# A change to a kernel

A Trainium2 kernel in Tile for eight cores. Each change is traced through the code before it is run; then its result is given, and at the end why.

## The inputs

From the reference program:

~~~python
kernel_name = 'mk_sandwich_d1_jaxref_r8_5503b9'
~~~

The reference program's inputs, by name, type and shape, before any split over the cores:

~~~text
L0_attn_inputs: bfloat16 [1, 2048, 512]
L0_attn_conv_w: bfloat16 [3, 512, 384]
L0_attn_conv_b: bfloat16 [384]
L0_attn_wq: bfloat16 [128, 16, 64]
L0_attn_bq: bfloat16 [16, 64]
L0_attn_wk: bfloat16 [128, 16, 64]
L0_attn_bk: bfloat16 [16, 64]
L0_attn_wv: bfloat16 [128, 16, 64]
L0_attn_bv: bfloat16 [16, 64]
L0_attn_wo: bfloat16 [16, 64, 128]
L0_attn_bo: bfloat16 [128]
L0_attn_proj_w: bfloat16 [128, 512]
L0_attn_proj_b: bfloat16 [512]
L0_ffn_W: bfloat16 [512, 512]
L0_ffn_b: bfloat16 [512]
L0_ffn_A: bfloat16 [8, 16, 512]
L0_ffn_B: bfloat16 [8, 512, 16]
L0_ffn_router_W: bfloat16 [8, 512]
L0_ffn_router_b: bfloat16 [8]
~~~

## The kernel

This version passes the check below.

~~~python
import numpy as np
import concourse.bass as bass
import concourse.tile as tile
from concourse import mybir
from concourse.libnrt import PhysicalAddress, get_dma_mask_from_physical, logical_to_physical_core_id
BF = mybir.dt.bfloat16
F32 = mybir.dt.float32
ALU = mybir.AluOpType
ACT = mybir.ActivationFunctionType
AX = mybir.AxisListType
N_CORES = 8
L, DM, W, H, DH = 2048, 512, 128, 16, 64
TOK = L // N_CORES
NEG = -8.0e9
EPS = 1e-5
RT = DM ** -0.5
Q_START, Q_END = 107, L - 1
GROUPS = [list(range(N_CORES))]
def input_shard_spec():
    return {"L0_attn_inputs": (None, ("core_a", "core_b", "hbm"), None)}
def route(arm):
    rank = arm.logical % N_CORES
    first = arm.logical - rank
    me = arm.pa.phys
    to = []
    for r in range(N_CORES):
        ph = logical_to_physical_core_id(first + r, arm.node_id_4, trn_type="TRN2")
        pa = PhysicalAddress.from_phys(ph)
        to.append((pa.rid, pa.pnc, get_dma_mask_from_physical(me, ph), get_dma_mask_from_physical(ph, me)))
    return rank, to
def kernel(tc, ins, outs):
    nc = tc.nc
    out = outs[0]
    x_d = ins["L0_attn_inputs"]
    tab = np.zeros((N_CORES, 128, 18), np.float32)
    for r in range(N_CORES):
        for t in range(2):
            g = r * TOK + t * 128 + np.arange(128)
            tab[r, :, t] = ((g >= Q_START) & (g < Q_END)).astype(np.float32)
        if r > 0:
            tab[r, :, 2 + r - 1] = 1.0
        if r < N_CORES - 1:
            tab[r, :, 10 + r + 1] = 1.0
    tab_d = nc.inline_tensor(tab, name="masktab")
    ET = mybir.EngineType
    with (
        tc.sbuf_pool(name="sb", bufs=1) as sb,
        tc.sbuf_pool(name="wk", bufs=2) as wk,
        tc.sbuf_pool(name="pp", bufs=4) as ppool,
        tc.psum_pool(name="psc", bufs=4) as psc,
        tc.psum_pool(name="pso", bufs=2) as pso,
        tc.psum_pool(name="psm", bufs=2) as psm,
        tc.manual_schedule(engines={ET.PE, ET.DVE, ET.Activation, ET.Pool}),
    ):
        ident = sb.tile([128, 128], BF, name="ident")
        nc.gpsimd.memset(ident[:], 0.0)
        nc.gpsimd.affine_select(out=ident[:], in_=ident[:], compare_op=ALU.not_equal, fill=1.0,
                                base=0, pattern=[[-1, 128]], channel_multiplier=1)
        xt = sb.tile([128, 2, DM], BF, name="xt")
        nc.sync.dma_start(out=xt[:, 0, :], in_=x_d[0, 0:128, :])
        nc.scalar.dma_start(out=xt[:, 1, :], in_=x_d[0, 128:256, :])
        cw = sb.tile([128, 3, 4, 3 * W], BF, name="cw")
        cwv = ins["L0_attn_conv_w"].rearrange("k (c p) o -> p k c o", p=128)
        for k in (1, 0, 2):
            nc.sync.dma_start(out=cw[:, k], in_=cwv[:, k])
        pid = nc.sync.partition_id()
        mt = sb.tile([128, 18], F32, name="mt")
        nc.sync.dma_start(out=mt[:], in_=tab_d[bass.ds(pid, 1), :, :].rearrange("o p c -> (o p) c"))
        rows = sb.tile([20, 128], BF, name="rows")
        nc.gpsimd.dma_start(out=rows[0:3, :], in_=ins["L0_attn_conv_b"].rearrange("(r c) -> r c", c=128))
        nc.gpsimd.dma_start(out=rows[3:11, :], in_=ins["L0_attn_bq"].rearrange("(j h) e -> j (h e)", h=2))
        nc.gpsimd.dma_start(out=rows[11:19, :], in_=ins["L0_attn_bk"].rearrange("(j h) e -> j (h e)", h=2))
        nc.gpsimd.dma_start(out=rows[19:20, :], in_=ins["L0_attn_bo"].rearrange("(r c) -> r c", c=128))
        wq = sb.tile([128, H * DH], BF, name="wq")
        wk_ = sb.tile([128, H * DH], BF, name="wk_")
        wv = sb.tile([128, H * DH], BF, name="wv")
        nc.gpsimd.dma_start(out=wq[:], in_=ins["L0_attn_wq"].rearrange("w h e -> w (h e)"))
        pw = sb.tile([128, DM], BF, name="pw")
        brow = sb.tile([10, DM], BF, name="brow")
        wo = sb.tile([128, 8, W], BF, name="wo")
        bvT = sb.tile([128, 8], BF, name="bvT")
        wf = sb.tile([128, 4, DM], BF, name="wf")
        bfm = sb.tile([128, 8, 4, 16], BF, name="bfm")
        af = sb.tile([128, DM], BF, name="af")
        rb = sb.tile([128, 8], BF, name="rb")
        def late_loads():
            nc.scalar.dma_start(out=wk_[:], in_=ins["L0_attn_wk"].rearrange("w h e -> w (h e)"))
            nc.scalar.dma_start(out=wv[:], in_=ins["L0_attn_wv"].rearrange("w h e -> w (h e)"))
            nc.scalar.dma_start(out=wo[:].rearrange("p (g i) d -> p g (i d)", g=2),
                                in_=ins["L0_attn_wo"].rearrange("(g a) e d -> g (a e d)", g=2).rearrange("g (p f) -> p g f", p=128))
            nc.scalar.dma_start(out=wf[:], in_=ins["L0_ffn_W"].rearrange("(c p) d -> p c d", p=128))
        def later_loads():
            nc.gpsimd.dma_start(out=pw[:], in_=ins["L0_attn_proj_w"][:, :])
            nc.gpsimd.dma_start(out=brow[0:1, :], in_=ins["L0_attn_proj_b"].rearrange("(r c) -> r c", r=1))
            nc.gpsimd.dma_start(out=brow[1:2, :], in_=ins["L0_ffn_b"].rearrange("(r c) -> r c", r=1))
            nc.gpsimd.dma_start(out=brow[2:10, :], in_=ins["L0_ffn_router_W"][:, :])
            nc.gpsimd.dma_start(out=bfm[:].rearrange("p e c r -> p e (c r)"), in_=ins["L0_ffn_B"].rearrange("e (p c) r -> p e (c r)", c=4))
            nc.gpsimd.dma_start(out=bvT[:].rearrange("p (g i) -> p g i", g=2),
                                in_=ins["L0_attn_bv"].rearrange("(g a) e -> g (a e)", g=2).rearrange("g (p i) -> p g i", p=128))
            nc.gpsimd.dma_start(out=af[:], in_=ins["L0_ffn_A"].rearrange("e r d -> (e r) d"))
            nc.gpsimd.dma_start(out=rb[:], in_=ins["L0_ffn_router_b"].rearrange("(r c) -> r c", r=1).to_broadcast([128, 8]))
        warm = sb.tile([128, 512], BF, name="warm")
        nc.vector.memset(warm[:], 0.0)
        mhalf = sb.tile([128, 1], F32, name="mhalf")
        nc.vector.memset(mhalf[:], -0.5)
        mcol = sb.tile([128, 1], BF, name="mcol")
        nc.vector.memset(mcol[:], -1.0 / DM)
        junk = sb.tile([128, 6, DM], BF, name="junk")
        nc.scalar.activation(junk[0:1, 0, 0:1], mhalf[0:1, :], ACT.Exp)
        negmax = [sb.tile([128, 128], BF, name=f"negmax{u}") for u in range(4)]
        for u in range(4):
            nc.vector.memset(negmax[u][:], 0.0)
        def spin(n, pool=pso, tag="o", into=None):
            wps = pool.tile([128, 256], F32, name="wps", tag=tag)[:] if into is None else into
            for _ in range(n):
                nc.tensor.matmul(wps, warm[:, 0:128], warm[:, 0:256], start=True, stop=True)
        spin(18)
        def rstd(var, n, name, eng=None):
            r = sb.tile([n, 1], F32, name=name)
            ve = sb.tile([n, 1], F32, name=name + "v")
            (eng or nc.gpsimd).tensor_scalar_add(ve[:], var, EPS)
            nc.gpsimd.tensor_tensor(r[:], ve[:], mhalf[0:n, :], op=ALU.pow)
            return r
        xnT = sb.tile([128, 4, TOK + 2], BF, name="xnT")
        nmean, mvs, rs, vxs = [], [], [], []
        for t in range(2):
            st = wk.tile([128, 6], F32, name="st")
            nc.vector.bn_stats(st[:], xt[:, t, :])
            mv = sb.tile([128, 2], F32, name=f"mv{t}")
            nc.vector.bn_aggr(mv[:], st[:])
            mvs.append(mv)
            ve = sb.tile([128, 1], F32, name=f"ve{t}")
            vxs.append(ve)
            nc.vector.tensor_scalar_add(ve[:], mv[:, 1:2], EPS)
            r = sb.tile([128, 1], F32, name=f"r1{t}")
            nc.gpsimd.tensor_tensor(r[:], ve[:], mhalf[:], op=ALU.pow)
            rs.append(r)
        pwc = sb.tile([128, DM], BF, name="pwc")
        browc = sb.tile([10, DM], BF, name="browc")
        fold = sb.tile([128, 2, 384], F32, name="fold")
        pms = sb.tile([128, 1], F32, name="pms")
        bms = sb.tile([10, 1], F32, name="bms")
        cent = ((pw, pwc, pms, 128, 2), (brow, browc, bms, 10, 3))
        def proj_fold():
            for src, dst, m, n, k in cent:
                nc.gpsimd.tensor_tensor(fold[0:n, k - 2, 0:256], src[:, 0:256], src[:, 256:512], op=ALU.add)
                nc.gpsimd.tensor_tensor(fold[0:n, k - 2, 256:384], fold[0:n, k - 2, 0:128], fold[0:n, k - 2, 128:256], op=ALU.add)
        def proj_sum(w):
            src, dst, m, n, k = cent[w]
            nc.scalar.activation(junk[0:n, k, 0:128], fold[0:n, k - 2, 256:384], ACT.Identity, scale=-1.0 / DM, accum_out=m[:])
        def proj_centre(w):
            src, dst, m, n, k = cent[w]
            nc.vector.tensor_scalar_add(dst[:], src[:], m[:])
        for t in range(2):
            xn = wk.tile([128, DM], BF, name="xn")
            nc.vector.tensor_scalar(xn[:], xt[:, t, :], mvs[t][:, 0:1], rs[t][:], op0=ALU.subtract, op1=ALU.mult)
            tp = psm.tile([128, 4, 128], BF, name="tp", tag="misc")
            for c in range(4):
                nc.tensor.transpose(tp[:, c, :], xn[:, c * 128:(c + 1) * 128], ident[:])
            if t == 0:
                nc.scalar.copy(xnT[:, :, 1:129], tp[:])
            else:
                nc.vector.tensor_copy(xnT[:, :, 129:257], tp[:])
        cps = [psc.tile([128, TOK], F32, name=f"cps{o}", tag="sc") for o in range(3)]
        def conv(k, t, o, first=False, last=False):
            for c in range(4):
                nc.tensor.matmul(cps[o][:, t * 128:(t + 1) * 128], cw[:, k, c, o * W:(o + 1) * W],
                                 xnT[:, c, k + t * 128:k + t * 128 + 128], start=first and c == 0, stop=last and c == 3)
        for o in range(3):
            conv(1, 0, o, first=True)
        for k, t in ((1, 1), (0, 1), (2, 0)):
            for o in range(3):
                conv(k, t, o)
        bnd = sb.tile([128, 4, 2], BF, name="bnd")
        nc.scalar.copy(bnd[:, :, 0:1], xnT[:, :, 256:257])
        nc.scalar.copy(bnd[:, :, 1:2], xnT[:, :, 1:2])
        late_loads()
        bnds = sb.tile([128, 8, 4, 2], BF, name="bnds")
        with tc.collective(replica_groups=GROUPS, shared_outs=[bnds[:]], sems=1) as cb:
            cb.remote_dma_broadcast_einops(bnds[:].rearrange("p r c s -> p r (c s)"), bnd[:].rearrange("p c s -> p (c s)"),
                                           remote_sem=cb.sems[0], repeat="R p f -> S p R f")
            cb.wait_inc(cb.sems[0], 16, acquire=[bnds[:]])
            bsel = sb.tile([128, 4, 2, 8], BF, name="bsel")
            nc.vector.tensor_tensor(bsel[:], bnds[:].rearrange("p r c s -> p c s r"),
                                    mt[:, 2:18].rearrange("p (o s r) -> p o s r", o=1, s=2).to_broadcast([128, 4, 2, 8]), op=ALU.mult)
            with nc.allow_low_precision("one of eight terms is nonzero"):
                for i in range(2):
                    nc.vector.tensor_reduce(xnT[:, :, i * (TOK + 1):i * (TOK + 1) + 1], bsel[:, :, i:i + 1, :], axis=AX.X, op=ALU.add)
        cmask = sb.tile([128, 1, 128], BF, name="cmask")
        nc.gpsimd.memset(cmask[:], 0.0)
        nc.gpsimd.affine_select(out=cmask[:], in_=cmask[:], compare_op=ALU.is_ge, fill=NEG,
                                base=0, pattern=[[0, 1], [-1, 128]], channel_multiplier=1)
        cmaskT = sb.tile([128, 1, 128], BF, name="cmaskT")
        nc.gpsimd.memset(cmaskT[:], 0.0)
        nc.gpsimd.affine_select(out=cmaskT[:], in_=cmaskT[:], compare_op=ALU.is_ge, fill=NEG,
                                base=0, pattern=[[0, 1], [1, 128]], channel_multiplier=-1)
        later_loads()
        for t in range(2):
            nm = sb.tile([128, 1], F32, name=f"nmean{t}")
            nc.gpsimd.tensor_scalar_mul(nm[:], mvs[t][:, 0:1], -1.0)
            nmean.append(nm)
        cols = sb.tile([128, 20], F32, name="cols")
        tpb = psm.tile([128, 20], BF, name="tpb", tag="misc")
        nc.tensor.transpose(tpb[:], rows[:], ident[0:20, 0:20])
        nc.vector.tensor_copy(cols[:], tpb[:])
        qT, kT, vT = [sb.tile([128, TOK], BF, name=f"qkv{o}") for o in range(3)]
        for o in range(3):
            conv(0, 0, o)
            conv(2, 1, o, last=True)
        nc.vector.tensor_scalar_add(qT[:], cps[0][:], cols[:, 0:1])
        nc.scalar.activation(kT[:], cps[1][:], ACT.Identity, bias=cols[:, 1:2])
        nc.vector.tensor_scalar_add(vT[:], cps[2][:], cols[:, 2:3])
        qh = sb.tile([128, 8, TOK], BF, name="qh")
        kh = sb.tile([128, 8, TOK], BF, name="kh")
        vh = sb.tile([128, 2, H, DH + 1], BF, name="vh")
        nc.gpsimd.memset(vh[:, :, :, DH:DH + 1], 1.0)
        hps = {}
        def heads(i, pool, tag):
            for w, wt, xT in (("k", wk_, kT), ("q", wq, qT)):
                ps = hps[w, i] = pool.tile([128, 2, TOK], F32, name="h" + w, tag=tag)
                for d in range(2):
                    j = 2 * i + d
                    nc.tensor.matmul(ps[:, d, :], wt[:, j * 128:(j + 1) * 128], xT[:], start=True, stop=True)
        def q_evac(i):
            nc.vector.tensor_tensor(qh[:, 2 * i:2 * i + 2, :], hps["q", i][:],
                                    cols[:, 3 + 2 * i:5 + 2 * i].unsqueeze(2).to_broadcast([128, 2, TOK]), op=ALU.add)
        def k_evac(i, eng):
            if eng is nc.vector:
                nc.vector.tensor_tensor(kh[:, 2 * i:2 * i + 2, :], hps["k", i][:],
                                        cols[:, 11 + 2 * i:13 + 2 * i].unsqueeze(2).to_broadcast([128, 2, TOK]), op=ALU.add)
            else:
                for d in range(2):
                    j = 2 * i + d
                    nc.scalar.activation(kh[:, j, :], hps["k", i][:, d, :], ACT.Identity, bias=cols[:, 11 + j:12 + j])
        vps = {}
        def vheads(b, n, pool, tag, w):
            ps = vps[b, n] = pool.tile([128, w], F32, name="vps", tag=tag)
            nc.tensor.matmul(ps[:], vT[:, b * 128:(b + 1) * 128], wv[:, n * w:(n + 1) * w], start=True, stop=True)
        def v_evac(b, n, w):
            hn = w // DH
            nc.scalar.copy(vh[:, b, n * hn:n * hn + hn, 0:DH], vps[b, n][:].rearrange("p (h e) -> p h e", e=DH))
        oT = sb.tile([128, 8, TOK], BF, name="oT")
        onat = [sb.tile([128, 8, 2, 64], BF, name=f"onat{b}") for b in range(2)]
        nmTs = [sb.tile([128, 128], BF, name=f"nmT{u}") for u in range(4)]
        sc_t, nm_t, st_t, o_t, pts = {}, {}, {}, {}, {}
        def mask(u, par, pool=psc, tag="sc"):
            t = pool.tile([128, 4, 128], F32, name=f"s{par}", tag=tag)
            sc_t.setdefault(u, []).append(t)
            nc.tensor.matmul(t[:], ident[:], cmask[:, 0:1, :].to_broadcast([128, 4, 128]), start=True, stop=False)
        def scores(u):
            b, g = divmod(u, 2)
            bs = slice(b * 128, (b + 1) * 128)
            s2 = sc_t[u]
            for i in range(4):
                for par in range(2):
                    hs = slice(par * 64, par * 64 + 64)
                    j = g * 4 + i
                    nc.tensor.matmul(s2[par][:, i, :], qh[hs, j, bs], kh[hs, j, bs], start=False, stop=(i == 3))
        def rowmax(u, par):
            nc.vector.tensor_reduce(negmax[u][:, par * 64:par * 64 + 4], sc_t[u][par][:], axis=AX.X, op=ALU.max, negate=True)
        def maxT(u):
            tpm = nm_t[u] = psm.tile([128, 128], BF, name="tpm", tag="misc")
            nc.tensor.transpose(tpm[:], negmax[u][:], ident[:])
        def max_evac(u):
            nc.vector.tensor_copy(nmTs[u][:], nm_t[u][:])
        def T_alloc(u):
            st_t[u] = [psc.tile([128, 4, 128], F32, name=f"t{par}", tag="sc") for par in range(2)]
        masked = set()
        def maskT(u, par):
            masked.add(u)
            nc.tensor.matmul(st_t[u][par][:], ident[:], cmaskT[:].to_broadcast([128, 4, 128]), start=True, stop=False)
        def scoresT(u):
            b, g = divmod(u, 2)
            bs = slice(b * 128, (b + 1) * 128)
            s2 = st_t[u]
            for i in range(4):
                for par in range(2):
                    hs = slice(par * 64, par * 64 + 64)
                    j = g * 4 + i
                    nc.tensor.matmul(s2[par][:, i, :], kh[hs, j, bs], qh[hs, j, bs], start=u not in masked, stop=False)
                    nc.tensor.matmul(s2[par][:, i, :], ident[hs, par * 64 + i:par * 64 + i + 1].to_broadcast([64, 128]), nmTs[u][hs, :],
                                     start=False, stop=u not in masked or i == 3)
        def expsel(u):
            for par in range(2):
                p = ppool.tile([128, 4, 128], BF, name="p")
                nc.scalar.activation(p[:], st_t[u][par][:], ACT.Exp, scale=0.125)
                if u not in masked:
                    nc.gpsimd.affine_select(out=p[:], in_=p[:], compare_op=ALU.is_ge, fill=0.0,
                                            base=0, pattern=[[0, 4], [1, 128]], channel_multiplier=-1)
                pts[u, par] = p
        recs = {}
        def pv(u, pars=(0, 1), pool=pso, tag="o"):
            b, g = divmod(u, 2)
            for par in pars:
                p = pts[u, par]
                o = pool.tile([128, 4, 65], F32, name="o", tag=tag)
                for i in range(4):
                    h = 2 * (g * 4 + i) + par
                    nc.tensor.matmul(o[:, i, :], p[:, i, :], vh[:, b, h, :], start=True, stop=True)
                o_t[u, par] = o
        def rec(u, pars=(0, 1)):
            for par in pars:
                r = recs[u, par] = sb.tile([128, 4], F32, name=f"rec{u}{par}")
                nc.vector.reciprocal(r[:], o_t[u, par][:, :, 64])
        def norm(u, pars=(0, 1)):
            b, g = divmod(u, 2)
            for par in pars:
                nc.vector.tensor_tensor(onat[b][:, g * 4:g * 4 + 4, par, :], o_t[u, par][:, :, 0:64],
                                        recs[u, par][:].unsqueeze(2).to_broadcast([128, 4, 64]), op=ALU.mult)
        to_t = {}
        def outT(u):
            b, g = divmod(u, 2)
            bs = slice(b * 128, (b + 1) * 128)
            tpo = psm.tile([128, 4, 128], BF, name="tpo", tag="misc")
            for i in range(4):
                nc.tensor.transpose(tpo[:, i, :], onat[b][:, g * 4:g * 4 + 4].rearrange("p j a (c i) -> p i (j a c)", i=4)[:, i, :], ident[:])
            to_t[u] = tpo
        def out_evac(u, eng):
            b, g = divmod(u, 2)
            (nc.scalar.copy if eng is nc.scalar else eng.tensor_copy)(oT[:, g * 4:g * 4 + 4, b * 128:(b + 1) * 128], to_t[u][:])
        fmn = sb.tile([128, 5], F32, name="fmn")
        wfT = sb.tile([128, 5, DM], BF, name="wfT")
        bfp = sb.tile([128, 4, 128], BF, name="bfp")
        def wsrc(dc, oc):
            return wf[:, oc, dc * 128:(dc + 1) * 128] if dc < 4 else bfp[:, oc, :]
        def ffn_means(dcs):
            if 0 in dcs:
                tw_t["mean"] = psm.tile([128, 5], F32, name="wmean", tag="misc")
            ps = tw_t["mean"]
            for dc in dcs:
                for oc in range(4):
                    nc.tensor.matmul(ps[:, dc:dc + 1], wsrc(dc, oc), mcol[:], start=(dc == 0 and oc == 0), stop=(dc == 4 and oc == 3))
        def means_evac():
            nc.scalar.copy(fmn[:], tw_t["mean"][:])
        bo2 = sb.tile([128, 1], F32, name="bo2")
        def bo_prep():
            bops = psm.tile([128, 1], F32, name="bops", tag="misc")
            for j in range(8):
                nc.tensor.matmul(bops[:], wo[:, j, :], bvT[:, j:j + 1], start=(j == 0), stop=(j == 7))
            tw_t["bo"] = bops
        def bo_evac():
            nc.vector.tensor_tensor(bo2[:], tw_t["bo"][:], cols[:, 19:20], op=ALU.add)
        tw_t = {}
        def ffn_T(dc):
            tp = tw_t[dc] = psm.tile([128, 4, 128], BF, name="tpw", tag="misc")
            for oc in range(4):
                nc.tensor.transpose(tp[:, oc, :], wsrc(dc, oc), ident[:])
        def ffn_evac(dc, eng):
            tp = tw_t[dc]
            dst = wfT[:, dc, :].rearrange("p (a b) -> p a b", a=4) if dc < 4 else wfT[:, dc, :].rearrange("p (b a) -> p a b", a=4)
            if eng is nc.scalar:
                nc.scalar.activation(dst, tp[:], ACT.Identity, bias=fmn[:, dc:dc + 1])
            else:
                nc.vector.tensor_scalar_add(dst, tp[:], fmn[:, dc:dc + 1])
        afT = sb.tile([128, 4, 128], BF, name="afT")
        rT = sb.tile([128, 4, 8], BF, name="rT")
        def a_T():
            tp = to_t["a"] = psc.tile([128, 4, 128], BF, name="tpa", tag="sc")
            for dc in range(4):
                nc.tensor.transpose(tp[:, dc, :], af[:, dc * 128:(dc + 1) * 128], ident[:])
        def aT_evac(eng):
            tp = to_t["a"]
            (nc.scalar.copy if eng is nc.scalar else eng.tensor_copy)(afT[:], tp[:])
        def r_T():
            tp = psm.tile([128, 4, 10], BF, name="tpr", tag="misc")
            for c in range(4):
                nc.tensor.transpose(tp[:, c, :], browc[:, c * 128:(c + 1) * 128], ident[0:10, 0:10])
            to_t["r"] = tp
        def rT_evac():
            nc.scalar.copy(rT[:], to_t["r"][:, :, 2:10])
        x1 = sb.tile([128, 2, DM], F32, name="x1")
        xn2T = sb.tile([128, 4, TOK], BF, name="xn2T")
        xn2s = [sb.tile([128, DM], BF, name=f"xn2_{b}") for b in range(2)]
        aTs = [sb.tile([128, 128], BF, name=f"aT{b}") for b in range(2)]
        sst = [[sb.tile([128, 1], F32, name=f"ss{b}{i}") for i in range(3)] for b in range(2)]
        ys, r_y, r_2, ap_t = {}, {}, {}, {}
        def wo_mm(b, g):
            if g == 0:
                ap_t[b] = (psc if b == 0 else pso).tile([128, 128], F32, name="aps", tag="sc" if b == 0 else "o")
            for j in range(g * 4, g * 4 + 4):
                nc.tensor.matmul(ap_t[b][:], wo[:, j, :], oT[:, j, b * 128:(b + 1) * 128], start=(j == 0), stop=(j == 7))
        def a_evac(b, eng):
            if eng is nc.scalar:
                nc.scalar.activation(aTs[b][:], ap_t[b][:], ACT.Identity, bias=bo2[:])
            else:
                eng.tensor_scalar_add(aTs[b][:], ap_t[b][:], bo2[:])
        def proj_bias(b):
            ys[b] = [psc.tile([128, DM], F32, name="yps", tag="sc")]
            for y in ys[b]:
                nc.tensor.matmul(y[:], ident[0:2, 0:1].to_broadcast([2, 128]), browc[0:2, :], start=True, stop=False)
        def proj(b):
            for y in ys[b]:
                nc.tensor.matmul(y[:], aTs[b][:], pwc[:], start=False, stop=True)
        def y_sq(b):
            nc.scalar.activation(junk[:, b, :], ys[b][0][:], ACT.Square, scale=RT, accum_out=sst[b][0][:])
        def y_cov(b):
            nc.vector.scalar_tensor_tensor(junk[:, 2 + b, :], ys[b][-1][:], 2.0 / DM, xt[:, b, :], op0=ALU.mult, op1=ALU.mult,
                                           accum_out=sst[b][1][:])
        ybf = [sb.tile([128, DM], BF, name=f"ybf{b}") for b in range(2)]
        wts = [[sb.tile([128, 1], BF, name=f"wt{b}{i}") for i in range(2)] for b in range(2)]
        def y_copy(b):
            nc.scalar.copy(ybf[b][:], ys[b][0][:])
        mrs = [sb.tile([128, 1], F32, name=f"mr{b}") for b in range(2)]
        def tok_m(b):
            nc.vector.tensor_tensor(mrs[b][:], mt[:, b:b + 1], r_y[b][:], op=ALU.mult)
        def tok_w(b):
            nc.vector.tensor_tensor(wts[b][0][:], mt[:, b:b + 1], r_2[b][:], op=ALU.mult)
            nc.vector.tensor_tensor(wts[b][1][:], mrs[b][:], r_2[b][:], op=ALU.mult)
        mps_t = []
        def mps_mm(b, first, last):
            if first:
                mps_t.append(psm.tile([128, 4], F32, name="mps", tag="misc"))
            for src, w in ((xt[:, b, :], wts[b][0]), (ybf[b][:], wts[b][1])):
                for c in range(4):
                    nc.tensor.matmul(mps_t[0][:, c:c + 1], src[:, c * 128:(c + 1) * 128], w[:],
                                     start=first and c == 0 and w is wts[b][0], stop=last and c == 3 and w is wts[b][1])
        v1s = [sb.tile([128, 1], F32, name=f"v1{b}") for b in range(2)]
        v2s = [sb.tile([128, 1], F32, name=f"v2{b}") for b in range(2)]
        def y_r(b, eng):
            r_y[b] = rstd(sst[b][0][:], 128, f"ry{b}", eng)
        def y_var(b, eng):
            for src, dst, add in ((sst[b][0], v1s[b], sst[b][1]), (v1s[b], v2s[b], vxs[b])):
                if eng is nc.scalar:
                    nc.scalar.activation(dst[:], src[:], ACT.Identity, scale=r_y[b][:], bias=add[:])
                else:
                    eng.tensor_scalar(dst[:], src[:], r_y[b][:], add[:], op0=ALU.mult, op1=ALU.add)
        def y_r2(b):
            r_2[b] = sb.tile([128, 1], F32, name=f"r2{b}")
            nc.gpsimd.tensor_tensor(r_2[b][:], v2s[b][:], mhalf[:], op=ALU.pow)
        def y_norm(b):
            nc.vector.scalar_tensor_tensor(x1[:, b, :], ys[b][-1][:], r_y[b][:], xt[:, b, :], op0=ALU.mult, op1=ALU.add)
        def x1_norm(b, eng):
            if eng is nc.scalar:
                nr = sb.tile([128, 1], F32, name=f"nr{b}")
                nc.gpsimd.tensor_tensor(nr[:], nmean[b][:], r_2[b][:], op=ALU.mult)
                nc.scalar.activation(xn2s[b][:], x1[:, b, :], ACT.Identity, scale=r_2[b][:], bias=nr[:])
            else:
                eng.tensor_scalar(xn2s[b][:], x1[:, b, :], nmean[b][:], r_2[b][:], op0=ALU.add, op1=ALU.mult)
        def xn2_T(b):
            tp = to_t["x", b] = psm.tile([128, 4, 128], BF, name="tpx", tag="misc")
            for c in range(4):
                nc.tensor.transpose(tp[:, c, :], xn2s[b][:, c * 128:(c + 1) * 128], ident[:])
        def xn2_evac(b, eng):
            (nc.scalar.copy if eng is nc.scalar else eng.tensor_copy)(xn2T[:, :, b * 128:(b + 1) * 128], to_t["x", b][:])
        fps = {}
        def fps_alloc(b):
            fps[b] = [(pso, psc)[b].tile([128, 256], F32, name="fps", tag=("o", "sc")[b]) for h in range(2)]
        def base_bias(b):
            for h in range(2):
                nc.tensor.matmul(fps[b][h][:], ident[0:2, 1:2].to_broadcast([2, 128]), browc[0:2, h * 256:h * 256 + 256], start=True, stop=False)
        def base(b, cs):
            for c in cs:
                for h in range(2):
                    nc.tensor.matmul(fps[b][h][:], xn2T[:, c, b * 128:(b + 1) * 128], wfT[:, c, h * 256:h * 256 + 256], start=False, stop=False)
        rb8 = sb.tile([128, 8], F32, name="rb8")
        onehot = sb.tile([128, 8], F32, name="onehot")
        def late_consts():
            nc.gpsimd.tensor_copy(bfp[:].rearrange("p c (e r) -> p e c r", r=16), bfm[:])
            nc.gpsimd.tensor_scalar_mul(rb8[:], rb[:], 1.0 / N_CORES)
            nc.gpsimd.memset(onehot[:], 2.0)
            nc.gpsimd.affine_select(out=onehot[:], in_=onehot[:], compare_op=ALU.is_ge, fill=0.0,
                                    base=0, pattern=[[-16, 8]], channel_multiplier=1)
            nc.gpsimd.affine_select(out=onehot[:], in_=onehot[:], compare_op=ALU.is_ge, fill=0.0,
                                    base=15, pattern=[[16, 8]], channel_multiplier=-1)
        V, S, G = nc.vector, nc.scalar, nc.gpsimd
        proj_fold()
        late_consts()
        heads(0, psc, "sc")
        q_evac(0)
        k_evac(0, S)
        heads(1, psc, "sc")
        q_evac(1)
        k_evac(1, S)
        heads(2, pso, "o")
        q_evac(2)
        k_evac(2, S)
        mask(0, 0)
        mask(0, 1)
        scores(0)
        rowmax(0, 0)
        heads(3, psm, "misc")
        q_evac(3)
        k_evac(3, S)
        rowmax(0, 1)
        mask(1, 0)
        mask(1, 1)
        vheads(0, 0, psm, "misc", 512)
        proj_sum(0)
        v_evac(0, 0, 512)
        scores(1)
        mask(2, 0, pso, "o")
        proj_sum(1)
        proj_centre(0)
        maxT(0)
        max_evac(0)
        rowmax(1, 0)
        rowmax(1, 1)
        mask(2, 1, pso, "o")
        T_alloc(0)
        scoresT(0)
        expsel(0)
        scores(2)
        vheads(0, 1, psm, "misc", 512)
        v_evac(0, 1, 512)
        rowmax(2, 0)
        maxT(1)
        max_evac(1)
        rowmax(2, 1)
        T_alloc(1)
        mask(3, 0)
        mask(3, 1)
        scoresT(1)
        expsel(1)
        scores(3)
        maxT(2)
        proj_centre(1)
        rowmax(3, 0)
        max_evac(2)
        rowmax(3, 1)
        pv(0)
        vheads(1, 0, psm, "misc", 512)
        v_evac(1, 0, 512)
        T_alloc(2)
        T_alloc(3)
        maskT(3, 0)
        scoresT(2)
        expsel(2)
        maxT(3)
        rec(0)
        norm(0, (0,))
        max_evac(3)
        norm(0, (1,))
        maskT(3, 1)
        vheads(1, 1, psm, "misc", 512)
        v_evac(1, 1, 512)
        scoresT(3)
        expsel(3)
        pv(1)
        rec(1)
        bo_prep()
        bo_evac()
        norm(1)
        outT(0)
        pv(2, pool=psc, tag="sc")
        ffn_means(range(0, 5))
        means_evac()
        out_evac(0, S)
        rec(2)
        norm(2)
        pv(3)
        proj_bias(0)
        outT(1)
        out_evac(1, S)
        rec(3)
        norm(3)
        outT(2)
        out_evac(2, S)
        wo_mm(0, 0)
        wo_mm(0, 1)
        a_evac(0, S)
        ffn_T(0)
        ffn_evac(0, V)
        outT(3)
        out_evac(3, V)
        proj_bias(1)
        wo_mm(1, 0)
        proj(0)
        y_sq(0)
        wo_mm(1, 1)
        a_evac(1, V)
        ffn_T(1)
        proj(1)
        y_sq(1)
        y_r(0, G)
        y_cov(0)
        y_copy(0)
        y_var(0, V)
        tok_m(0)
        y_r(1, V)
        y_cov(1)
        y_r2(0)
        ffn_evac(1, S)
        ffn_T(2)
        y_copy(1)
        r_T()
        rT_evac()
        y_var(1, V)
        tok_m(1)
        y_r2(1)
        a_T()
        y_norm(0)
        tok_w(0)
        ffn_evac(2, S)
        ffn_T(3)
        spin(6, pso, "o")
        x1_norm(0, S)
        tok_w(1)
        fps_alloc(0)
        spin(6, into=fps[0][0][:])
        base_bias(0)
        mps_mm(0, True, False)
        mps_mm(1, False, True)
        mq = sb.tile([128, 4], BF, name="mq")
        nc.vector.tensor_copy(mq[:], mps_t[0][:])
        lps = psm.tile([128, 8], F32, name="lps", tag="misc")
        for c in range(4):
            nc.tensor.matmul(lps[:], mq[:, c:c + 1].to_broadcast([128, 128]), rT[:, c, :], start=(c == 0), stop=(c == 3))
        mine = sb.tile([128, 8], F32, name="mine")
        nc.vector.scalar_tensor_tensor(mine[:], lps[:], 1.0 / (Q_END - Q_START), rb8[:], op0=ALU.mult, op1=ALU.add)
        every = sb.tile([128, 8, 8], F32, name="every")
        allo = [[sb.tile([128, 8, 256], BF, name=f"allo{b}{h}") for h in range(2)] for b in range(2)]
        fin = [[sb.tile([128, 256], BF, name=f"fin{b}{h}") for h in range(2)] for b in range(2)]
        ov = out[0].rearrange("(r t p) d -> t p r d", r=8, t=2)
        with tc.collective(replica_groups=GROUPS, shared_outs=[every[:]] + [allo[b][h][:] for b in range(2) for h in range(2)], sems=9) as cc:
            recv = cc.sems[0]
            cc.remote_dma_broadcast_einops(every[:], mine[:], remote_sem=recv, repeat="R p f -> S p R f")
            cc.wait_inc(recv, 16, acquire=[every[:]])
            xn2_T(0)
            xn2_evac(0, S)
            y_norm(1)
            x1_norm(1, V)
            ffn_evac(3, S)
            ffn_T(4)
            aT_evac(S)
            fps_alloc(1)
            spin(6, into=fps[1][0][:])
            base_bias(1)
            base(0, range(2))
            xn2_T(1)
            base(0, range(2, 4))
            tps = psm.tile([128, TOK], F32, name="tps", tag="misc")
            traw = [sb.tile([128, 128], BF, name=f"traw{b}") for b in range(2)]
            def lora_t(b):
                bs = slice(b * 128, (b + 1) * 128)
                for c in range(4):
                    nc.tensor.matmul(tps[:, bs], afT[:, c, :], xn2T[:, c, bs], start=(c == 0), stop=(c == 3))
            lora_t(0)
            lg = sb.tile([128, 8], F32, name="lg")
            nc.vector.tensor_reduce(lg[:], every[:].rearrange("p r e -> p e r"), axis=AX.X, op=ALU.add)
            nm = sb.tile([128, 1], F32, name="nm")
            nc.vector.tensor_reduce(nm[:], lg[:], axis=AX.X, op=ALU.max, negate=True)
            xn2_evac(1, V)
            ex = sb.tile([128, 8], F32, name="ex")
            sm = sb.tile([128, 1], F32, name="sm")
            nc.scalar.activation(ex[:], lg[:], ACT.Exp, bias=nm[:], accum_out=sm[:])
            nc.scalar.copy(traw[0][:], tps[:, 0:128])
            ffn_evac(4, S)
            ex2 = sb.tile([128, 8], F32, name="ex2")
            num = sb.tile([128, 1], F32, name="num")
            nc.vector.scalar_tensor_tensor(ex2[:], ex[:], 1.0, onehot[:], op0=ALU.mult, op1=ALU.mult, accum_out=num[:])
            rsm = sb.tile([128, 1], F32, name="rsm")
            nc.vector.reciprocal(rsm[:], sm[:])
            ts = [sb.tile([128, 128], BF, name=f"ts{b}") for b in range(2)]
            sqs = [[sb.tile([128, 1], F32, name=f"sq{b}{h}") for h in range(2)] for b in range(2)]
            def lora_scale(b):
                nc.vector.tensor_scalar(ts[b][:], traw[b][:], num[:], rsm[:], op0=ALU.mult, op1=ALU.mult)
            def lora(b):
                for h in range(2):
                    nc.tensor.matmul(fps[b][h][:], ts[b][:], wfT[:, 4, h * 256:h * 256 + 256], start=False, stop=True)
            def f_rstd(b):
                for h in range(2):
                    nc.scalar.activation(junk[:, 4 + b, h * 256:h * 256 + 256], fps[b][h][:], ACT.Square, scale=RT, accum_out=sqs[b][h][:])
                ve = sb.tile([128, 1], F32, name=f"vf{b}")
                nc.vector.tensor_scalar(ve[:], sqs[b][0][:], EPS, sqs[b][1][:], op0=ALU.add, op1=ALU.add)
                r = sb.tile([128, 1], F32, name=f"rf{b}")
                nc.gpsimd.tensor_tensor(r[:], ve[:], mhalf[:], op=ALU.pow)
                rfs.append(r)
            def finish(b):
                for h in range(2):
                    cs = slice(h * 256, h * 256 + 256)
                    nc.vector.scalar_tensor_tensor(fin[b][h][:], fps[b][h][:], rfs[b][:], x1[:, b, cs], op0=ALU.mult, op1=ALU.add)
            rfs = []
            base(1, range(2))
            lora_scale(0)
            lora(0)
            base(1, range(2, 4))
            f_rstd(0)
            lora_t(1)
            nc.scalar.copy(traw[1][:], tps[:, 128:256])
            lora_scale(1)
            lora(1)
            finish(0)
            f_rstd(1)
            finish(1)
            pieces = [(b, h) for b in range(2) for h in range(2)]
            for arm in tc.SwitchCoreId([ET.Pool, ET.SP, ET.Activation], n=256):
                rank, to = route(arm)
                if rank == 0:
                    near = [r for r in range(1, N_CORES) if to[r][3].bit_count() == 16]
                    far = [r for r in range(1, N_CORES) if r not in near]
                    for b, h in pieces:
                        nc.gpsimd.dma_start(out=ov[b, :, 0, h * 256:h * 256 + 256], in_=fin[b][h][:])
                    for q, (b, h) in enumerate(pieces):
                        cs = slice(h * 256, h * 256 + 256)
                        for eng, k, ranks in ((nc.sync, 1 + 2 * q, near), (nc.scalar, 2 + 2 * q, far)):
                            if not ranks:
                                continue
                            runs = []
                            for r in ranks:
                                if runs and runs[-1][1] == r:
                                    runs[-1][1] = r + 1
                                else:
                                    runs.append([r, r + 1])
                            cc.wait_inc(cc.sems[k], sum(to[r][3].bit_count() for r in ranks), acquire=[allo[b][h][:, i:j] for i, j in runs])
                            for i, j in runs:
                                eng.dma_start(out=ov[b, :, i:j, cs], in_=allo[b][h][:, i:j, :])
                else:
                    rid, pnc, mask_, _ = to[0]
                    for q, (b, h) in enumerate(pieces):
                        k = 1 + 2 * q if mask_.bit_count() == 16 else 2 + 2 * q
                        cc.remote_dma(allo[b][h][:, rank, :], fin[b][h][:], remote_sem=cc.sems[k], pid=pnc, routing_id=rid, dma_engine_mask=mask_)
~~~

## The check

Each version is built for the chip and then run in the instruction-level simulator with its race detector on. The run must end, and the outputs must be finite and agree with the reference within bounds. A version can fail by a data race, a semaphore race, a deadlock, NaN or inf, wrong values, a read of memory that it has not written, or a refusal by the build. The simulator fills memory that was never written with NaN and refuses most reads of bytes that still belong to an earlier tile. Tile gives a tile its slot at its first write; tiles of one tag take their slots in the order in which the code first writes them, while other ready work may be reordered; a deadlock over slots is found when the kernel is built.

## Change 1, to the kernel above

~~~diff
--- before.py
+++ after.py
@@ -543,8 +543,8 @@
         outT(0)
         pv(2, pool=psc, tag="sc")
         ffn_means(range(0, 5))
+        out_evac(0, S)
         means_evac()
-        out_evac(0, S)
         rec(2)
         norm(2)
         pv(3)
@@ -558,21 +558,21 @@
         wo_mm(0, 0)
         wo_mm(0, 1)
         a_evac(0, S)
-        ffn_T(0)
-        ffn_evac(0, V)
         outT(3)
         out_evac(3, V)
-        proj_bias(1)
         wo_mm(1, 0)
         proj(0)
         y_sq(0)
         wo_mm(1, 1)
         a_evac(1, V)
-        ffn_T(1)
+        proj_bias(1)
+        ffn_T(0)
         proj(1)
+        ffn_evac(0, V)
         y_sq(1)
         y_r(0, G)
         y_cov(0)
+        ffn_T(1)
         y_copy(0)
         y_var(0, V)
         tok_m(0)
@@ -592,14 +592,15 @@
         tok_w(0)
         ffn_evac(2, S)
         ffn_T(3)
-        spin(6, pso, "o")
+        fps_alloc(0)
+        spin(8, into=fps[0][0][:])
+        base_bias(0)
         x1_norm(0, S)
         tok_w(1)
-        fps_alloc(0)
-        spin(6, into=fps[0][0][:])
-        base_bias(0)
         mps_mm(0, True, False)
         mps_mm(1, False, True)
+        fps_alloc(1)
+        spin(2, into=fps[1][0][:])
         mq = sb.tile([128, 4], BF, name="mq")
         nc.vector.tensor_copy(mq[:], mps_t[0][:])
         lps = psm.tile([128, 8], F32, name="lps", tag="misc")
@@ -615,15 +616,14 @@
             recv = cc.sems[0]
             cc.remote_dma_broadcast_einops(every[:], mine[:], remote_sem=recv, repeat="R p f -> S p R f")
             cc.wait_inc(recv, 16, acquire=[every[:]])
+            spin(4, into=fps[1][0][:])
             xn2_T(0)
             xn2_evac(0, S)
             y_norm(1)
             x1_norm(1, V)
             ffn_evac(3, S)
             ffn_T(4)
-            aT_evac(S)
-            fps_alloc(1)
-            spin(6, into=fps[1][0][:])
+            spin(4, into=fps[1][0][:])
             base_bias(1)
             base(0, range(2))
             xn2_T(1)
@@ -634,16 +634,17 @@
                 bs = slice(b * 128, (b + 1) * 128)
                 for c in range(4):
                     nc.tensor.matmul(tps[:, bs], afT[:, c, :], xn2T[:, c, bs], start=(c == 0), stop=(c == 3))
-            lora_t(0)
             lg = sb.tile([128, 8], F32, name="lg")
             nc.vector.tensor_reduce(lg[:], every[:].rearrange("p r e -> p e r"), axis=AX.X, op=ALU.add)
             nm = sb.tile([128, 1], F32, name="nm")
             nc.vector.tensor_reduce(nm[:], lg[:], axis=AX.X, op=ALU.max, negate=True)
-            xn2_evac(1, V)
             ex = sb.tile([128, 8], F32, name="ex")
             sm = sb.tile([128, 1], F32, name="sm")
             nc.scalar.activation(ex[:], lg[:], ACT.Exp, bias=nm[:], accum_out=sm[:])
+            aT_evac(S)
+            lora_t(0)
             nc.scalar.copy(traw[0][:], tps[:, 0:128])
+            xn2_evac(1, V)
             ffn_evac(4, S)
             ex2 = sb.tile([128, 8], F32, name="ex2")
             num = sb.tile([128, 1], F32, name="num")
~~~

### Trace

1. Hunks in order.
 - (a) `out_evac(0, S)` and `means_evac()` swap: ACT order only, "misc" tiles `tpo0` and `wmean`.
 - (b) `ffn_T(0)`, `ffn_evac(0, V)`, `proj_bias(1)` and `ffn_T(1)` move later: PE and DVE order, tags "misc" and "sc".
 - (c) The "o" tile `wps` of `spin(6, pso, "o")` goes; `fps_alloc(0)`, `spin(8)` and `base_bias(0)` move before `x1_norm(0, S)`.
 - (d) `fps_alloc(1)` and `spin(2)` move before `mq`: tag "sc".
 - (e) Inside the collective, `spin(4)` appears twice, into `fps[1][0]`.
 - (f) `aT_evac(S)` moves behind the Exp, `lora_t(0)` behind that in the text, and `xn2_evac(1, V)` behind the `traw[0]` copy.

2. (a) Does either ACT copy wait on something behind it? `out_evac(0, S)` needs `outT(0)`; `means_evac` needs `ffn_means`, which PE issues before `outT(1)`. The next "misc" tile, `tpo1`, needs one release, and both evacuations precede `out_evac(1, S)`. `fmn` is still written before the first `ffn_evac`. Closed.

3. (b) "misc", two slots. First-write order is now `tpo0, wmean, tpo1, tpo2, tpo3, tpw0, tpw1, tpw2, tpr, tpw3, mps`.
 - `tpo3` needs `out_evac(1, S)`, ahead on ACT.
 - `tpw0` needs `out_evac(2, S)`, ahead of `a_evac(0, S)`.
 - `tpw1` needs `out_evac(3, V)`, `tpw2` needs `ffn_evac(0, V)`, `tpr` needs `ffn_evac(1, S)`, and `tpw3` needs `ffn_evac(2, S)` or `rT_evac`.

 Each release depends only on PE work earlier than the writer it unblocks.

4. (b) continued: could `proj(1)` meet an unset accumulator or a stuck operand? PE runs `wo_mm(1, 1)`, `proj_bias(1)`, `ffn_T(0)`, `proj(1)`. `proj_bias(1)` has `start=True` on `ys[1]`, so the `start=False` product adds to the bias. DVE runs `out_evac(3)`, `a_evac(1)`, `ffn_evac(0)`, so `aTs[1]` does not wait for `tpw0`. The slot for `ys[1]` comes from `pv(2)`, already finished by `norm(2)`.

5. (c) "o", two slots. The tail is `o30, o31, aps1, fps0[0], fps0[1]`. `aps1` takes one slot after `norm(3)`. `fps0[0]`, first written by `spin(8)`, takes the other; `fps0[1]`, first written by `base_bias(0)`, can take the slot of `aps1` after `a_evac(1, V)`. The spin writes [128, 256] fp32 from finite `warm`, and `base_bias(0)` restarts both halves. Each PSUM tile has its own bank, so `start` in one half cannot clear the bits of the other: the Trainium skill's PSUM page limits that clearing to the output's 2 KiB bank. `browc` was centred by `proj_centre(1)`.

6. (d) "sc", four slots, the tightest place. The tail is `o20, o21, ys0, aps0, ys1, tpa, fps1[0], fps1[1]`. At `spin(2)`, `tpa` is live until the now later `aT_evac`, and `ys1` until `y_norm(1)`. Are two others free? `aps0` ends at `a_evac(0, S)`, and `ys0` at `y_norm(0)`, which precedes `tok_w(0)` on DVE and needs nothing from PE after `proj(1)`. So `fps1[0]` and `fps1[1]` fit: four live tiles in four slots. PE does not block before `lps`.

7. (e) The spins write only `fps[1][0]`, before `base_bias(1)` issues `start=True` on both halves. Same-engine writes in PE order leave no sum to damage.

8. (f) "misc" order: `tpw3, mps, lps, tpx0, tpw4, tpx1, tps`. At `lora_t(0)` the live tiles are `tpw4` and `tpx1`. `tpw4` ends at `ffn_evac(4, S)`, behind the `traw[0]` copy that needs `tps`. Is that a cycle? `tpx1` ends at `xn2_evac(1, V)`; DVE reaches it after `lg` and `nm`, with nothing from ACT's Exp between. It therefore frees a slot for `tps` independently. The starting code also wrote `lora_t(0)` before this evacuation, so its relation to the `xn2T` read is unchanged.

9. (f) continued, the ACT chain: Exp waits for `nm`, `aT_evac` follows, `lora_t(0)` waits for `afT`, then the `traw[0]` copy runs. Exp depends on `every`, whose sender `mine` precedes all of this on every core. DVE's next wait on Exp is `ex2`, after `xn2_evac(1, V)`. The chain is longer but acyclic. `afT` is written before both `lora_t` calls; `xn2T` columns 128:256 are written before `base(1)`. The sender, count 16 and final semaphores are untouched.

10. Weighing: no operand changes engine or memory, and no value is read before its writer. The riskiest new access is the first write of `fps[1][0]` while `tpa` and `ys1` are live; the `y_norm(0)` release of `ys0`, with `aps0` free, closes it. The second is `tps`, closed by `xn2_evac(1, V)`. The forecast is a pass.

Verdict before the run: it passes the check (chance of passing: 87 in 100).

### Result

The version passed the check.

## Why change 1 passed

A near version read memory that it had not written, or went out of bounds:

~~~text
concourse.bass_interp.WorkerFailure: Worker process crashed during simulation: 1 (exit code 1), 2 (exit code 1), 3 (exit code 1), 4 (exit code 1), 5 (exit code 1), 6 (exit code 1), 7 (exit code 1), 8 (exit code 1)
Worker 1 raised RuntimeError: Attempt to read data for sbuf tensor afT_359 (id: 71) accessed memory that's uninitialized
(The other workers' errors are in this exception's `raised`, and on stderr.)
~~~

From that version to this one:

~~~diff
--- before.py
+++ after.py
@@ -635,5 +635,4 @@
                 for c in range(4):
                     nc.tensor.matmul(tps[:, bs], afT[:, c, :], xn2T[:, c, bs], start=(c == 0), stop=(c == 3))
-            lora_t(0)
             lg = sb.tile([128, 8], F32, name="lg")
             nc.vector.tensor_reduce(lg[:], every[:].rearrange("p r e -> p e r"), axis=AX.X, op=ALU.add)
@@ -644,4 +643,5 @@
             nc.scalar.activation(ex[:], lg[:], ACT.Exp, bias=nm[:], accum_out=sm[:])
             aT_evac(S)
+            lora_t(0)
             nc.scalar.copy(traw[0][:], tps[:, 0:128])
             xn2_evac(1, V)
~~~

The weak place is the move of `aT_evac(S)` behind the Exp. The only writer of `afT` is that call; its readers are the matmuls of `lora_t`, which take `afT[:, c, :]`. The rule comes from the code and the message: Tile derives dependencies from instructions as they are traced, so a read traced before its writer gets no wait on it. Here `aT_evac(S)` is written directly before `lora_t(0)`, and `lora_t(1)` follows much later, so both reads wait for the copy.

The near version differs only in where `lora_t(0)` stands: before the `lg` reduction, ahead of `aT_evac(S)`. Nothing had then written `afT`. All eight workers crashed, and the one error printed, that of worker 1, is a read of the uninitialized `sbuf tensor afT_359`. The message names no instruction, but `lora_t(0)` is the only reader of `afT` that this version traces before `aT_evac(S)`. The starting kernel was protected by `aT_evac(S)` right after `ffn_T(4)`, ahead of `lora_t(0)`.

The move also has to avoid a slot cycle. `tps` needs a "misc" slot while `tpw4` and `tpx1` are live. `ffn_evac(4, S)` stands behind the `traw[0]` copy on ACT, but `xn2_evac(1, V)` on DVE waits for nothing from `tps`, so it frees one.

On a chip. No chip run of this version is shown, and a pass in the simulator leaves that open.

The trace in hindsight. The forecast was right. Step 9 decided it: "`afT` is written before both `lora_t` calls". It states the fact without saying that the order of tracing makes the wait. Step 8 closed the slot question for `tps` correctly. Step 6 has one false remark, "PE does not block before `lps`": `mps_mm` stands before `lps` and reads `wts`, which DVE writes in `tok_w(0)` and `tok_w(1)`, so PE waits there. Its slot count, four live tiles in four "sc" slots, holds. The pass settles the doubts about "sc" and "misc" slots in the build and the simulator.

To carry over. When a change delays the only writer of a tile in a Tile kernel, check that every reader is still written after it, since a reader traced first has nothing to wait for; then check that the later position closes no cycle over the tag's slots.
